# A change to a kernel

A Trainium2 kernel in raw Bass. Each change is traced through the code before it is run; then its result is given, and at the end why.

## The inputs

From the reference program:

~~~python
kernel_name = 'mk_flamingo_gated_d1_seqx_r4_4fb9d1'
~~~

The reference program's inputs, by name, type and shape:

~~~text
x: float32 [4, 1024, 256]
ctx_1024: float32 [4, 154, 256]
mask_BxS2_bk0: bool [4, 154]
g_xattn: float32 [1]
g_ffn: float32 [1]
L0_xattn_W_Q: float32 [256, 256]
L0_xattn_b_Q: float32 [256]
L0_xattn_W_K: float32 [256, 256]
L0_xattn_b_K: float32 [256]
L0_xattn_W_V: float32 [256, 256]
L0_xattn_b_V: float32 [256]
L0_xattn_W_O: float32 [256, 256]
L0_xattn_b_O: float32 [256]
L0_ffn_w_gate: int32 [768, 256]
L0_ffn_w_up: int32 [768, 256]
L0_ffn_w_down: int32 [256, 768]
~~~

## The kernel

This version passes the check below. Parts that the changes do not touch are left out, as marked.

~~~python
from contextlib import ExitStack
import concourse.bass as bass
from concourse import mybir
ALU = mybir.AluOpType
ACT = mybir.ActivationFunctionType
AX = mybir.AxisListType
F32 = mybir.dt.float32
F16 = mybir.dt.float16
I32 = mybir.dt.int32
U8 = mybir.dt.uint8
P = 128
EPS = 1e-5
WEIGHT_SCALE = 1.0 / 127.0
BATCH, SEQ, DIM = 4, 1024, 256
KEYS = 154
HEADS = 16
DH = DIM // HEADS
HIDDEN = 768
CHUNK = 512
TILES = CHUNK // P
CHUNKS = BATCH * SEQ // CHUNK
PER_BATCH = SEQ // CHUNK
DT = DIM // P
HT = HIDDEN // P
PAIRS = HEADS // 2
GROUPS = PAIRS // 2
PAIR_KEYS = 2 * KEYS
ROWS = 103
TILE_ROWS = [ROWS, ROWS, PAIR_KEYS - 2 * ROWS]
SPLIT = KEYS - ROWS
ST_PER_GROUP = 2 * len(TILE_ROWS)
ST_PER_CHUNK = GROUPS * ST_PER_GROUP
# ... lines 33 to 44 stand in the diff
    out_rows = out.rearrange("b (n p) d -> p (b n) d", p=P)
    with ExitStack() as ctx:
        def sb(name, shape, dtype=F32, stack=ctx):
            return stack.enter_context(nc.sbuf_tensor(name, shape, dtype))
        def sem(name, stack=ctx):
            return stack.enter_context(nc.semaphore(name))
        x_sb = sb("x_sb", [P, CHUNKS * TILES, DIM])
        ident = sb("ident", [P, P])
        ffn_gate = sb("ffn_gate", [P, 1])
        wi_gu = sb("wi_gu", [P, DT, 2, HIDDEN], I32)
        wi_d = sb("wi_d", [P, HT, DIM], I32)
# ... lines 56 to 61 left out
        xh = sb("xh", [P, TILES, DIM])
        xh_t = sb("xh_t", [P, DT, CHUNK])
        weights_loaded = sem("weights_loaded")
        with ExitStack() as att_stack:
            attention(nc, att_stack, sb, sem, x_rows, x_sb, ident, ffn_gate, wi_gu, wi_d, stats,
# ... lines 67 to 72 left out
def first(n):
    return isinstance(n, int) and n == 0
# ... lines 75 to 83 left out
        last = dve.bn_stats(stats[:, t, :], x_sb[:, TILES * n + t, :])
# ... lines 85 to 88 left out
        last = dve.bn_aggr(mean_var[:, t, :], stats[:, t, :])
    last.then_inc(stats_done, 1)
def normalise_rows(dve, n, x_sb, xh, mean_var, rstd, pool_step, xt_psum, normed):
# ... lines 92 to 95 left out
        last = dve.tensor_scalar(xh[:, t, :], x_sb[:, TILES * n + t, :], mean_var[:, t, 0:1],
                                 rstd[:, t:t + 1], ALU.subtract, ALU.mult)
    last.then_inc(normed, 1)
def attention(nc, st, sb, sem, x_rows, x_sb, ident, ffn_gate, wi_gu, wi_d, stats, mean_var, var_eps,
              eps, minus_half, rstd, xh, xh_t, weights_loaded, ctx_t, mask, g_xattn, g_ffn,
              w_q, b_q, w_k, b_k, w_v, b_v, w_o, b_o, w_gate_t, w_up_t, w_down_t):
    def a_sb(name, shape, dtype=F32):
        return sb(name, shape, dtype, st)
    def a_sem(name):
        return sem(name, st)
    wq = a_sb("wq", [P, DT, DIM])
    wk = a_sb("wk", [P, DT, DIM])
    wv = a_sb("wv", [P, DT, DIM])
    wo = a_sb("wo", [P, DT, DIM])
    bq = a_sb("bq", [P, DT])
    bk = a_sb("bk", [P, DT])
    bv = a_sb("bv", [P, DIM])
    bo = a_sb("bo", [P, DIM])
    gates = a_sb("gates", [P, 2])
    att_gate = a_sb("att_gate", [P, 1])
    ctx2 = a_sb("ctx2", [P, DT, BATCH, 2, KEYS])
    mask_u8 = a_sb("mask_u8", [P, BATCH, KEYS], U8)
    mask_f = a_sb("mask_f", [P, BATCH, KEYS])
    some_valid = a_sb("some_valid", [P, BATCH])
# ... lines 120 to 125 stand in the diff
    k_stack = a_sb("k_stack", [P, BATCH, PAIRS, PAIR_KEYS], F16)
    v_all = a_sb("v_all", [P, BATCH, PAIRS, 4, 2, DH])
    v_cur = a_sb("v_cur", [P, PAIRS, 4, 2, DH])
    v_mid = a_sb("v_mid", [P, DIM])
    head_rows = a_sb("head_rows", [P, 2])
    q_hi = a_sb("q_hi", [P, DT, CHUNK], F16)
    q_lo = a_sb("q_lo", [P, DT, CHUNK], F16)
    q_stack = a_sb("q_stack", [P, 2, PAIRS, CHUNK], F16)
    waiter = a_sb("waiter", [P, 1])
    neg_max = a_sb("neg_max", [P, TILES, HEADS])
    neg_max_t = a_sb("neg_max_t", [HEADS, CHUNK], F16)
    probs = a_sb("probs", [P, 2 * ST_PER_GROUP, CHUNK])
    ou = a_sb("ou", [P, 2, CHUNK])
    rec = a_sb("rec", [P, 2, TILES, 4])
    att = a_sb("att", [P, TILES, DIM])
    att_t = a_sb("att_t", [P, DT, CHUNK])
# ... lines 142 to 155 stand in the diff
    k_step = a_sem("k_step")
    k_split = a_sem("k_split")
# ... lines 158 to 163 stand in the diff
    pool_step = a_sem("pool_step")
    normed = a_sem("normed")
    residual_ready = a_sem("residual_ready")
    xt_psum = a_sem("xt_psum")
    xt_sb = a_sem("xt_sb")
    q_psum = a_sem("q_psum")
    q_hi_done = a_sem("q_hi_done")
    q_lo_done = a_sem("q_lo_done")
    q_stacked = a_sem("q_stacked")
    mx_psum = a_sem("mx_psum")
    mx_reduced = a_sem("mx_reduced")
    mxt_psum = a_sem("mxt_psum")
    mxt_sb = a_sem("mxt_sb")
    max_stacked = a_sem("max_stacked")
    st_psum = a_sem("st_psum")
    exp_done = a_sem("exp_done")
    v_ready = [a_sem(f"v_ready{g}") for g in range(GROUPS)]
    pv_psum = a_sem("pv_psum")
    pv_sb = a_sem("pv_sb")
    nt_psum = a_sem("nt_psum")
    rec_done = a_sem("rec_done")
    att_done = a_sem("att_done")
    at_psum = a_sem("at_psum")
# ... lines 187 to 228 stand in the diff
                for block_row, part in ((0, q_hi), (32, q_hi), (64, q_lo)):
                    for j in range(4):
                        sp.dma_start(q_stack[block_row:block_row + 32, parity, j:PAIRS:4, :],
                                     part[32 * j:32 * j + 32, :, :]).then_inc(q_stacked, 16)
            def stack_max(n, parity):
                sp.wait_ge(mxt_sb, n + 1)
                for r in range(2):
                    sp.dma_start(q_stack[MAX_ROW + r:MAX_ROW + r + 1, parity, :, :],
                                 neg_max_t[r:HEADS:2, :]).then_inc(max_stacked, 16)
            def next_v(c, b, g):
# ... lines 239 to 304 stand in the diff
            prepare(1)
            with pool.Fori(0, CHUNKS - 2) as c:
                prepare(c + 2)
        @block.scalar
# ... lines 309 to 327 stand in the diff
                    act.wait_ge(pv_psum, GROUPS * c + (i // ST_PER_GROUP - 1 + CREDIT["pv_psum"]))
                n = TILE_ROWS[i % 3]
                act.activation(probs[0:n, i % (2 * ST_PER_GROUP), :], st_bank[i % 2][0:n, :], ACT.Exp,
                               scale=EXP_SCALE).then_inc(exp_done, 1)
# ... lines 332 to 374 stand in the diff
            dve.sem_inc(mx_reduced, CREDIT["mx_reduced"])
            dve.sem_inc(x1_done, CREDIT["x1_done"])
            def chunk_stats(n):
# ... lines 378 to 403 stand in the diff
                    for b in range(2):
                        last = dve.tensor_scalar(k_f[:, t, 2 * half + b, :],
                                                 st_bank[half][:, b * KEYS:b * KEYS + KEYS], bk[:, t:t + 1],
                                                 some_valid[:, 2 * half + b:2 * half + b + 1], ALU.add, ALU.mult)
                    last.then_inc(k_step, 1)
                dve.wait_ge(k_step, 3 * t + 2)
# ... lines 410 to 452 stand in the diff
                if not first(n):
# ... lines 454 to 461 stand in the diff
                dve.wait_ge(at_psum, DT * c + CREDIT["at_psum"])
                dst = att[:, :, 4 * DH * g:4 * DH * (g + 1)].rearrange("q t (h d) -> q t h d", h=4)
                dve.tensor_tensor(dst, src[:, :, :, 0, :], rec[:, g % 2].unsqueeze(3).broadcast_to([P, TILES, 4, DH]),
                                  ALU.mult).then_inc(att_done, 1)
            def residual(c, u):
# ... lines 467 to 498 stand in the diff
        @block.tensor
        def _(pe):
            pe.sem_inc(pv_psum, CREDIT["pv_psum"])
            pe.sem_inc(nt_psum, CREDIT["nt_psum"])
# ... lines 503 to 562 stand in the diff
                last.then_inc(nt_psum, 1)
            def att_transposes(c, t):
                pe.wait_ge(att_done, GROUPS * c + 2 * t + 2)
# ... lines 566 to 583 stand in the diff
                        pe.wait_ge(k_step, half + 1)
                    for k in range(DT):
# ... lines 586 to 679 stand in the diff
        return sb(name, shape, dtype, st)
    def f_sem(name):
        return sem(name, st)
    w_gu = f_sb("w_gu", [P, DT, 2, HIDDEN])
    w_d = f_sb("w_d", [P, HT, DIM])
    waiter = f_sb("f_waiter", [P, 1])
    silu = f_sb("silu", [P, 2, CHUNK])
    hidden = f_sb("hidden", [P, 2, HT, CHUNK])
    out_gate = f_sb("out_gate", [P, 1])
    def bank(name):
        return st.enter_context(nc.psum_tensor(name, [P, 512], F32))
# ... lines 691 to 700 left out
    xt_sb = f_sem("f_xt_sb")
# ... lines 702 to 718 left out
            def chunk(c, parity):
                sp.wait_ge(y_done, 2 * c + (2 + Y_CREDIT))
                rows = bass.ds(TILES * c, TILES)
                sp.dma_start(out_rows[:, rows, :], x_sb[:, rows, :]).then_inc(stored, 16)
# ... lines 723 to 726 left out
            def chunk(n, parity):
                inverse_deviation(pool, n, stats_done, pool_step, var_eps, mean_var, eps, minus_half, rstd)
# ... lines 729 to 732 left out
            def chunk(c, parity):
                for t in range(DT):
                    act.wait_ge(xt_psum, DT * c + t + 1)
                    if not first(c) and t == 0:
                        act.wait_ge(up_psum, HT * c)
                    act.copy(xh_t[:, t, :], xt_bank[t][:, :]).then_inc(xt_sb, 1)
                for h in range(HT):
                    act.wait_ge(gate_psum, HT * c + h + 1)
                    if not (first(c) and h < 2):
                        act.wait_ge(hidden_done, HT * c + h - 1)
                    act.activation(silu[:, h % 2, :], gate_bank[h % 2][:, :], ACT.Silu).then_inc(silu_done, 1)
# ... lines 744 to 748 left out
            def chunk_stats(n):
                row_stats(dve, n, x_sb, stats, mean_var, stats_step, stats_done, normed, waiter)
            def chunk_norm(n):
                normalise_rows(dve, n, x_sb, xh, mean_var, rstd, pool_step, xt_psum, normed)
# ... lines 753 to 779 left out
            def x_transposes(n):
                pe.wait_ge(normed, n + 1)
                for t in range(DT):
                    if not first(n):
                        pe.wait_ge(xt_sb, DT * n)
                    for i in range(TILES):
                        last = pe.transpose(xt_bank[t][:, P * i:P * i + P], xh[:, i, P * t:P * t + P], ident[:])
                    last.then_inc(xt_psum, 1)
# ... lines 788 to 818 left out
def kernel(**inputs):
# ... lines 820 to 841 left out
    for name, value in laid_out.items():
        value = _np.ascontiguousarray(value)
        arrays[f"in_{name}_dram"] = value
        args.append(nc.dram_tensor(f"in_{name}_dram", value.shape, _mybir.dt.from_np(value.dtype), kind="ExternalInput").ap())
# ... lines 846 to 849 left out
~~~

## The check

Each version is built for the chip and then run in the instruction-level simulator with its race detector on. The run must end, and the outputs must be finite and agree with the reference within bounds. A version can fail by a data race, a semaphore race, a deadlock, NaN or inf, wrong values, a read of memory that it has not written, or a refusal by the build. The simulator fills memory that was never written with NaN and refuses most reads of bytes that still belong to an earlier tile.

## Change 1, to the kernel above

~~~diff
--- before.py
+++ after.py
@@ -33,12 +33,12 @@
 PV_PARTS = [(0, 0), (1, 1), (1, 0), (2, 1)]
 QK_SCALE = 16.0
 MASK_ROW = 3 * 32
-MAX_ROW = MASK_ROW + 1
-STACK_ROWS = MAX_ROW + 2
+MAX_ROW = P - 2
 MASK_ONE = 32768.0
 MAX_UNIT = 4096.0
 EXP_SCALE = 1.0 / (QK_SCALE * QK_SCALE * DH ** 0.5)
 STACK_DMAS = 3 * 4
+K_STACK_DMAS = 3 * 2 + BATCH + 3
 def flamingo_block(nc, x, ctx_t, mask, g_xattn, g_ffn, w_q, b_q, w_k, b_k, w_v, b_v, w_o, b_o,
                    w_gate_t, w_up_t, w_down_t, out):
     x_rows = x.rearrange("b (n p) d -> p (b n) d", p=P)
@@ -120,6 +120,7 @@
     mask_row = a_sb("mask_row", [P, BATCH, KEYS], F16)
     mask_ones = a_sb("mask_ones", [P, CHUNK], F16)
     unit_row = a_sb("unit_row", [P, KEYS], F16)
+    k_scratch = nc.dram_tensor("k_scratch", (2, DIM, BATCH * KEYS), F16).ap()
     k_f = a_sb("k_f", [P, DT, BATCH, KEYS])
     k_hi = a_sb("k_hi", [P, DT, BATCH, KEYS], F16)
     k_lo = a_sb("k_lo", [P, DT, BATCH, KEYS], F16)
@@ -142,14 +143,24 @@
     def bank(name):
         return st.enter_context(nc.psum_tensor(name, [P, 512], F32))
     work = [bank(f"work{i}") for i in range(2)]
-    mx_bank = [bank(f"mx_bank{i}") for i in range(2)]
+    mx_bank = [bank(f"mx_bank{i}") for i in range(3)]
     st_bank = [bank(f"st_bank{i}") for i in range(2)]
-    pv_bank = [bank(f"pv_bank{i}") for i in range(2)]
-    att_params = a_sem("att_params")
+    pv_bank = bank("pv_bank")
+    k_params = a_sem("k_params")
+    q_params = a_sem("q_params")
+    v_params = a_sem("v_params")
+    o_params = a_sem("o_params")
+    mask_loaded = a_sem("mask_loaded")
+    gate_params = a_sem("gate_params")
+    bv_loaded = a_sem("bv_loaded")
     x_first = a_sem("x_first")
+    x_second = a_sem("x_second")
     x_rest = a_sem("x_rest")
     pool_init = a_sem("pool_init")
+    zeroed = a_sem("zeroed")
     params_ready = a_sem("params_ready")
+    wo_ready = a_sem("wo_ready")
+    bo_ready = a_sem("bo_ready")
     gates_tanh = a_sem("gates_tanh")
     mask_step = a_sem("mask_step")
     k_psum = a_sem("k_psum")
@@ -158,6 +169,7 @@
     v_psum = a_sem("v_psum")
     v_step = a_sem("v_step")
     v_done = a_sem("v_done")
+    k_bounced = a_sem("k_bounced")
     k_stacked = a_sem("k_stacked")
     stats_done = a_sem("stats_done")
     stats_step = a_sem("stats_step")
@@ -187,42 +199,34 @@
     at_sb = a_sem("at_sb")
     o_psum = a_sem("o_psum")
     x1_done = a_sem("x1_done")
+    v_banks = [st_bank[0], st_bank[1], pv_bank]
     MX = TILES * PAIRS
-    CREDIT = {"mx_reduced": 2, "exp_done": 2, "pv_psum": 2, "pv_sb": 2, "nt_psum": 2, "at_psum": DT,
+    MX_STEPS = [0, 11, 22, MX]
+    CREDIT = {"mx_reduced": 3, "exp_done": 2, "pv_psum": 2, "pv_sb": 2, "nt_psum": 2, "at_psum": DT,
               "o_psum": 2, "x1_done": 2}
     def all_chunks(engine, chunk):
         with engine.Fori(0, BATCH - 1) as b:
             for j in range(PER_BATCH):
-                chunk(b * PER_BATCH + j, b, j, True, True)
+                chunk(b * PER_BATCH + j, b, j)
         for j in range(PER_BATCH):
-            chunk((BATCH - 1) * PER_BATCH + j, BATCH - 1, j, j < PER_BATCH - 1, False)
+            chunk((BATCH - 1) * PER_BATCH + j, BATCH - 1, j)
+    def peeled(b):
+        return isinstance(b, int)
     with nc.Block() as block:
         @block.sync
         def _(sp):
+            rows = lambda w: w.rearrange("(t p) n -> p t n", p=P)
+            keys_t = rows(ctx_t).rearrange("p t (b k) -> p t b k", b=BATCH)
+            sp.dma_start(wk[:], rows(w_k)).then_inc(k_params, 16)
+            for t in range(DT):
+                sp.dma_start(ctx2[:, t, :, 0, :], keys_t[:, t]).then_inc(k_params, 16)
+            sp.dma_start(bk[:], b_k).then_inc(k_params, 16)
             sp.dma_start(x_sb[:, 0:TILES, :], x_rows[:, 0:TILES, :]).then_inc(x_first, 16)
-            rows = lambda w: w.rearrange("(t p) n -> p t n", p=P)
-            wide = lambda b: b.rearrange("(a n) -> a n", a=1)
-            loads = [(ctx2[:, :, :, i, :], rows(ctx_t).rearrange("p t (b k) -> p t b k", b=BATCH)) for i in range(2)]
-            loads += [
-                (wq[:], rows(w_q)), (wk[:], rows(w_k)), (wv[:], rows(w_v)), (wo[:], rows(w_o)),
-                (bq[:], b_q), (bk[:], b_k),
-                (bv[:], wide(b_v).broadcast_to([P, DIM])), (bo[:], wide(b_o).broadcast_to([P, DIM])),
-                (gates[:, 0:1], wide(g_xattn).broadcast_to([P, 1])), (gates[:, 1:2], wide(g_ffn).broadcast_to([P, 1])),
-                (mask_u8[:], mask.unsqueeze(0).broadcast_to([P, BATCH, KEYS])),
-            ]
-            split = []
-            for dst, src in loads:
-                if len(dst.shape) == 4:
-                    split += [(dst[:, t], src[:, t]) for t in range(DT)]
-                else:
-                    split.append((dst, src))
-            for dst, src in split:
-                sp.dma_start(dst, src).then_inc(att_params, 16)
-            assert len(split) == PARAM_DMAS
-            sp.dma_start(x_sb[:, TILES:, :], x_rows[:, TILES:, :]).then_inc(x_rest, 16)
-            sp.dma_start(wi_gu[:, :, 0, :], rows(w_gate_t)).then_inc(weights_loaded, 16)
-            sp.dma_start(wi_gu[:, :, 1, :], rows(w_up_t)).then_inc(weights_loaded, 16)
-            sp.dma_start(wi_d[:], rows(w_down_t)).then_inc(weights_loaded, 16)
+            sp.dma_start(wq[:], rows(w_q)).then_inc(q_params, 16)
+            sp.dma_start(bq[:], b_q).then_inc(q_params, 16)
+            for t in range(DT):
+                sp.dma_start(ctx2[:, t, :, 1, :], keys_t[:, t]).then_inc(v_params, 16)
+            sp.dma_start(wv[:], rows(w_v)).then_inc(v_params, 16)
             def stack_q(n, parity):
                 sp.wait_ge(q_hi_done, DT * n + DT)
                 sp.wait_ge(q_lo_done, DT * n + DT)
@@ -239,66 +243,84 @@
                 sp.wait_ge(pv_psum, GROUPS * c + (g + 1 + CREDIT["pv_psum"]))
                 sp.dma_start(v_cur[0:ROWS, 2 * g:2 * g + 2, :, :, :],
                              v_all[0:ROWS, b + 1, 2 * g:2 * g + 2, :, :, :]).then_inc(v_ready[g], 16)
-            sp.wait_ge(pool_init, 5)
             sp.wait_ge(k_split, DT)
-            for block_row, part in ((0, k_hi), (32, k_lo), (64, k_hi)):
-                for t in range(DT):
-                    for j in range(4):
-                        for r in range(2):
-                            sp.dma_start(
-                                k_stack[block_row + DH * r:block_row + DH * r + DH, :, 4 * t + j,
-                                        r * KEYS:r * KEYS + KEYS],
-                                part[32 * j + DH * r:32 * j + DH * r + DH, t, :, :]).then_inc(k_stacked, 16)
-            sp.wait_ge(pool_init, 10)
-            for parity in range(2):
-                sp.dma_start(q_stack[MASK_ROW:MASK_ROW + 1, parity, :, :],
-                             mask_ones[0:1, :].unsqueeze(1).broadcast_to([1, PAIRS, CHUNK])).then_inc(k_stacked, 16)
+            for i, part in enumerate((k_hi, k_lo)):
+                sp.dma_start(k_scratch[i].rearrange("(t p) n -> p t n", p=P),
+                             part[:].rearrange("p t b k -> p t (b k)")).then_inc(k_bounced, 16)
+            sp.wait_ge(pool_init, 4)
+            sp.wait_ge(k_bounced, 32)
+            for block_row, i in ((0, 0), (32, 1), (64, 0)):
+                for r in range(2):
+                    row = block_row + DH * r
+                    sp.dma_start(k_stack[row:row + DH, :, :, r * KEYS:r * KEYS + KEYS],
+                                 k_scratch[i].rearrange("(a r d) (b k) -> r d b a k", r=2, d=DH, k=KEYS)[r]
+                                 ).then_inc(k_stacked, 16)
             sp.wait_ge(mask_step, 4)
             for b in range(BATCH):
-                for r in range(2):
-                    sp.dma_start(k_stack[MASK_ROW:MASK_ROW + 1, b, :, r * KEYS:r * KEYS + KEYS],
-                                 mask_row[0:1, b, :].unsqueeze(1).broadcast_to([1, PAIRS, KEYS])).then_inc(k_stacked, 16)
-                    sp.dma_start(k_stack[MAX_ROW + r:MAX_ROW + r + 1, b, :, r * KEYS:r * KEYS + KEYS],
-                                 unit_row[0:1, :].unsqueeze(1).broadcast_to([1, PAIRS, KEYS])).then_inc(k_stacked, 16)
+                sp.dma_start(k_stack[MASK_ROW:MASK_ROW + 1, b, :, :].rearrange("q a (r k) -> q (a r) k", r=2),
+                             mask_row[0:1, b, :].unsqueeze(1).broadcast_to([1, HEADS, KEYS])).then_inc(k_stacked, 16)
+            sp.wait_ge(pool_init, 8)
+            sp.wait_ge(zeroed, 1)
+            for r in range(2):
+                sp.dma_start(k_stack[MAX_ROW + r:MAX_ROW + r + 1, :, :, r * KEYS:r * KEYS + KEYS]
+                             .rearrange("q b a k -> q (b a) k"),
+                             unit_row[0:1, :].unsqueeze(1).broadcast_to([1, BATCH * PAIRS, KEYS])).then_inc(k_stacked, 16)
+            sp.dma_start(q_stack[MASK_ROW:MASK_ROW + 1, :, :, :].rearrange("q s a n -> q (s a) n"),
+                         mask_ones[0:1, :].unsqueeze(1).broadcast_to([1, 2 * PAIRS, CHUNK])).then_inc(k_stacked, 16)
             stack_q(0, 0)
+            sp.dma_start(x_sb[:, TILES:2 * TILES, :], x_rows[:, TILES:2 * TILES, :]).then_inc(x_second, 16)
+            sp.dma_start(wo[:], rows(w_o)).then_inc(o_params, 16)
             sp.wait_ge(v_step, 2 + 4)
             sp.wait_ge(v_done, 2)
             for g in range(GROUPS):
                 sp.dma_start(v_cur[0:ROWS, 2 * g:2 * g + 2, :, :, :],
                              v_all[0:ROWS, 0, 2 * g:2 * g + 2, :, :, :]).then_inc(v_ready[g], 16)
+            stack_q(1, 1)
             stack_max(0, 0)
-            def chunk(c, b, j, prepares, more_batches):
-                if prepares:
-                    stack_q(c + 1, 1 - j)
-                if j == PER_BATCH - 1 and more_batches:
+            sp.dma_start(x_sb[:, 2 * TILES:, :], x_rows[:, 2 * TILES:, :]).then_inc(x_rest, 16)
+            sp.dma_start(wi_gu[:, :, 0, :], rows(w_gate_t)).then_inc(weights_loaded, 16)
+            sp.dma_start(wi_gu[:, :, 1, :], rows(w_up_t)).then_inc(weights_loaded, 16)
+            sp.dma_start(wi_d[:], rows(w_down_t)).then_inc(weights_loaded, 16)
+            def chunk(c, b, j):
+                moves_v = j == PER_BATCH - 1 and not peeled(b)
+                if moves_v:
                     for g in range(GROUPS - 1):
                         next_v(c, b, g)
-                if prepares:
+                if not (peeled(b) and j == PER_BATCH - 1):
                     stack_max(c + 1, 1 - j)
-                if j == PER_BATCH - 1 and more_batches:
+                if moves_v:
                     next_v(c, b, GROUPS - 1)
+                if not peeled(b):
+                    stack_q(c + 2, j)
             all_chunks(sp, chunk)
             sp.wait_ge(weights_loaded, 48)
         @block.gpsimd
         def _(pool):
+            wide = lambda v: v.rearrange("(a n) -> a n", a=1)
+            pool.dma_start(mask_u8[:], mask.unsqueeze(0).broadcast_to([P, BATCH, KEYS])).then_inc(mask_loaded, 16)
+            pool.dma_start(gates[:, 0:1], wide(g_xattn).broadcast_to([P, 1])).then_inc(gate_params, 16)
+            pool.dma_start(gates[:, 1:2], wide(g_ffn).broadcast_to([P, 1])).then_inc(gate_params, 16)
+            pool.dma_start(bv[:], wide(b_v).broadcast_to([P, DIM])).then_inc(bv_loaded, 16)
+            pool.dma_start(bo[:], wide(b_o).broadcast_to([P, DIM])).then_inc(gate_params, 16)
             pool.memset(ident[:], 0.0).then_inc(pool_init, 1)
-            pool.memset(k_stack[:].rearrange("p b a k -> p (b a k)").bitcast(mybir.dt.uint32), 0).then_inc(pool_init, 1)
-            pool.memset(head_rows[:], 1.0).then_inc(pool_init, 1)
             pool.memset(minus_half[:], -0.5).then_inc(pool_init, 1)
             pool.memset(eps[:], EPS).then_inc(pool_init, 1)
-            pool.wait_ge(pool_init, 5)
+            pool.memset(k_stack[:].rearrange("p b a k -> p (b a k)").bitcast(mybir.dt.uint32), 0).then_inc(pool_init, 1)
+            pool.wait_ge(pool_init, 4)
             pool.affine_select(out=ident[:], in_=ident[:], compare_op=ALU.not_equal, fill=1.0, base=0,
                                pattern=[[-1, P]], channel_multiplier=1).then_inc(pool_init, 1)
+            pool.memset(head_rows[:], 1.0).then_inc(pool_init, 1)
+            pool.memset(unit_row[:], MAX_UNIT).then_inc(pool_init, 1)
+            pool.memset(mask_ones[:], MASK_ONE).then_inc(pool_init, 1)
+            pool.wait_ge(pool_init, 6)
             pool.affine_select(out=head_rows[:, 0:1], in_=head_rows[:, 0:1], compare_op=ALU.is_gt, fill=0.0,
                                base=SPLIT, pattern=[[0, 1]], channel_multiplier=-1).then_inc(pool_init, 1)
             pool.affine_select(out=head_rows[:, 1:2], in_=head_rows[:, 1:2], compare_op=ALU.is_ge, fill=0.0,
                                base=-SPLIT, pattern=[[0, 1]], channel_multiplier=1).then_inc(pool_init, 1)
-            pool.memset(unit_row[:], MAX_UNIT).then_inc(pool_init, 1)
-            pool.memset(mask_ones[:], MASK_ONE).then_inc(pool_init, 1)
             def prepare(n):
                 inverse_deviation(pool, n, stats_done, pool_step, var_eps, mean_var, eps, minus_half, rstd)
                 pool.wait_ge(normed, n + 1)
-                pool.wait_ge(params_ready, 5)
+                pool.wait_ge(bo_ready, 1)
                 rows_n = x_sb[:, bass.ds(TILES * n, TILES), :]
                 pool.tensor_tensor(rows_n, rows_n, bo[:].unsqueeze(1).broadcast_to([P, TILES, DIM]), ALU.add).then_inc(residual_ready, 1)
             prepare(0)
@@ -309,19 +331,20 @@
         def _(act):
             act.sem_inc(exp_done, CREDIT["exp_done"])
             act.sem_inc(pv_sb, CREDIT["pv_sb"])
-            act.wait_ge(att_params, 16 * PARAM_DMAS)
-            act.activation(att_gate[:], gates[:, 0:1], ACT.Tanh).then_inc(gates_tanh, 1)
-            act.activation(ffn_gate[:], gates[:, 1:2], ACT.Tanh).then_inc(gates_tanh, 1)
+            act.wait_ge(q_params, 32)
+            act.mul(wq[:], wq[:], QK_SCALE).then_inc(params_ready, 1)
+            act.mul(bq[:], bq[:], QK_SCALE).then_inc(params_ready, 1)
+            act.wait_ge(params_ready, 2)
             def xt_copy(n, t):
                 act.wait_ge(xt_psum, DT * n + t + 1)
                 if not first(n):
                     act.wait_ge(q_psum, DT * n)
-                act.copy(xh_t[:, t, :], work[t][:, :]).then_inc(xt_sb, 1)
+                act.copy(xh_t[:, t, :], work[1 - t][:, :]).then_inc(xt_sb, 1)
             def q_copy(n, t):
                 act.wait_ge(q_psum, DT * n + t + 1)
                 if not first(n):
                     act.wait_ge(q_stacked, 16 * STACK_DMAS * n)
-                act.activation(q_hi[:, t, :], work[t][:, :], ACT.Identity, bias=bq[:, t:t + 1]).then_inc(q_hi_done, 1)
+                act.activation(q_hi[:, t, :], work[1 - t][:, :], ACT.Identity, bias=bq[:, t:t + 1]).then_inc(q_hi_done, 1)
             def exp_tile(c, i):
                 act.wait_ge(st_psum, ST_PER_CHUNK * c + i + 1)
                 if i % ST_PER_GROUP == 0:
@@ -332,43 +355,41 @@
             def pv_copy(c, g):
                 act.wait_ge(pv_psum, GROUPS * c + (g + 1 + CREDIT["pv_psum"]))
                 act.wait_ge(nt_psum, GROUPS * c + (g - 1 + CREDIT["nt_psum"]))
-                act.copy(ou[:, g % 2, :], pv_bank[g % 2][:, :]).then_inc(pv_sb, 1)
+                act.copy(ou[:, g % 2, :], pv_bank[:, :]).then_inc(pv_sb, 1)
             def at_copy(c, t):
                 act.wait_ge(at_psum, DT * c + (t + 1 + CREDIT["at_psum"]))
                 act.wait_ge(o_psum, 2 * c + CREDIT["o_psum"])
                 act.copy(att_t[:, t, :], work[0][:, :]).then_inc(at_sb, 1)
-            act.mul(wq[:], wq[:], QK_SCALE).then_inc(params_ready, 1)
-            act.mul(bq[:], bq[:], QK_SCALE).then_inc(params_ready, 1)
-            act.wait_ge(params_ready, 5)
-            for t in range(DT):
-                xt_copy(0, t)
-            for t in range(DT):
-                q_copy(0, t)
-            def chunk(c, b, j, prepares, more_batches):
-                n = c + 1
-                exp_tile(c, 0)
-                if prepares:
-                    xt_copy(n, 0)
-                exp_tile(c, 1)
-                if prepares:
-                    xt_copy(n, 1)
-                exp_tile(c, 2)
-                if prepares:
-                    q_copy(n, 0)
-                exp_tile(c, 3)
-                exp_tile(c, 4)
-                if prepares:
-                    q_copy(n, 1)
-                exp_tile(c, 5)
+            def prepare_q(n):
+                for t in range(DT):
+                    xt_copy(n, t)
+                for t in range(DT):
+                    q_copy(n, t)
+            prepare_q(0)
+            act.wait_ge(gate_params, 48)
+            act.wait_ge(o_params, 16)
+            act.activation(att_gate[:], gates[:, 0:1], ACT.Tanh).then_inc(gates_tanh, 1)
+            act.activation(ffn_gate[:], gates[:, 1:2], ACT.Tanh).then_inc(gates_tanh, 1)
+            act.wait_ge(gates_tanh, 2)
+            act.activation(wo[:], wo[:], ACT.Copy, scale=att_gate[:, 0:1]).then_inc(wo_ready, 1)
+            act.activation(bo[:], bo[:], ACT.Copy, scale=att_gate[:, 0:1]).then_inc(bo_ready, 1)
+            prepare_q(1)
+            for i in range(ST_PER_GROUP):
+                exp_tile(0, i)
+            def chunk(c, b, j):
                 for g in range(1, GROUPS):
                     for i in range(ST_PER_GROUP):
                         exp_tile(c, ST_PER_GROUP * g + i)
                         if i == 3:
                             pv_copy(c, g - 1)
-                    if g == 3:
-                        at_copy(c, 0)
+                at_copy(c, 0)
                 pv_copy(c, GROUPS - 1)
+                if not peeled(b):
+                    prepare_q(c + 2)
                 at_copy(c, 1)
+                if not (peeled(b) and j == PER_BATCH - 1):
+                    for i in range(ST_PER_GROUP):
+                        exp_tile(c + 1, i)
             all_chunks(act, chunk)
         @block.vector
         def _(dve):
@@ -378,26 +399,19 @@
                 row_stats(dve, n, x_sb, stats, mean_var, stats_step, stats_done, normed, waiter)
             def chunk_norm(n):
                 normalise_rows(dve, n, x_sb, xh, mean_var, rstd, pool_step, xt_psum, normed)
-            dve.wait_ge(x_first, 16)
-            chunk_stats(0)
-            chunk_norm(0)
-            dve.wait_ge(att_params, 16 * PARAM_DMAS)
-            dve.tensor_scalar(wk[:], wk[:], QK_SCALE, None, ALU.mult).then_inc(params_ready, 1)
-            dve.tensor_scalar(bk[:], bk[:], QK_SCALE, None, ALU.mult).then_inc(params_ready, 1)
-            dve.wait_ge(gates_tanh, 2)
-            dve.tensor_scalar(wo[:], wo[:], att_gate[:, 0:1], None, ALU.mult).then_inc(v_step, 1)
-            dve.tensor_scalar(bo[:], bo[:], att_gate[:, 0:1], None, ALU.mult).then_inc(params_ready, 1)
-            dve.wait_ge(params_ready, 5)
+            dve.memset(q_stack[96:P, :, :, :].rearrange("p s a n -> p (s a n)").bitcast(mybir.dt.uint32), 0).then_inc(zeroed, 1)
+            dve.wait_ge(mask_loaded, 16)
             dve.tensor_copy(mask_f[:], mask_u8[:]).then_inc(mask_step, 1)
             dve.wait_ge(mask_step, 1)
             dve.tensor_reduce(some_valid[:], mask_f[:], AX.X, ALU.min).then_inc(mask_step, 1)
             dve.wait_ge(mask_step, 2)
-            dve.tensor_scalar(some_valid[:], some_valid[:], -1.0, 1.0, ALU.mult, ALU.add).then_inc(mask_step, 1)
+            dve.tensor_scalar(some_valid[:], some_valid[:], -QK_SCALE, QK_SCALE, ALU.mult, ALU.add).then_inc(mask_step, 1)
             dve.wait_ge(mask_step, 3)
             for b in range(BATCH):
-                last = dve.tensor_scalar(mask_row[:, b, :], mask_f[:, b, :], some_valid[:, b:b + 1], -MASK_ONE,
-                                         ALU.mult, ALU.mult)
+                last = dve.tensor_scalar(mask_row[:, b, :], mask_f[:, b, :], some_valid[:, b:b + 1],
+                                         -MASK_ONE / QK_SCALE, ALU.mult, ALU.mult)
             last.then_inc(mask_step, 1)
+            dve.wait_ge(k_params, 64)
             for t in range(DT):
                 for half in range(2):
                     dve.wait_ge(k_psum, 2 * t + half + 1)
@@ -410,43 +424,46 @@
                 dve.tensor_copy(k_hi[:, t], k_f[:, t]).then_inc(k_step, 1)
                 dve.wait_ge(k_step, 3 * t + 3)
                 dve.tensor_tensor(k_lo[:, t], k_f[:, t], k_hi[:, t], ALU.subtract).then_inc(k_split, 1)
+            dve.wait_ge(x_first, 16)
+            chunk_stats(0)
+            chunk_norm(0)
             def q_low(n, t):
                 dve.wait_ge(q_hi_done, DT * n + t + 1)
                 if not first(n):
                     dve.wait_ge(q_stacked, 16 * STACK_DMAS * n)
-                dve.scalar_tensor_tensor(q_lo[:, t, :], work[t][:, :], bq[:, t:t + 1], q_hi[:, t, :],
+                dve.scalar_tensor_tensor(q_lo[:, t, :], work[1 - t][:, :], bq[:, t:t + 1], q_hi[:, t, :],
                                          ALU.add, ALU.subtract).then_inc(q_lo_done, 1)
-            for t in range(DT):
-                q_low(0, t)
-            dve.wait_ge(x_rest, 16)
-            chunk_stats(1)
-            chunk_norm(1)
             dve.memset(v_all[:, :, :, :, 1, :], 1.0)
             dve.memset(v_all[96:P, :, :, 3, 0, :], 0.0).then_inc(v_step, 1)
-            dve.wait_ge(v_step, 2)
+            dve.memset(v_cur[96:P, :, :, :, :], 0.0).then_inc(zeroed, 1)
+            for t in range(DT):
+                q_low(0, t)
+            dve.memset(probs[96:P, :, :].rearrange("p s n -> p (s n)"), 0.0).then_inc(zeroed, 1)
+            dve.wait_ge(x_second, 16)
+            chunk_stats(1)
+            dve.wait_ge(v_step, 1)
             dve.wait_ge(pool_init, 10)
+            dve.wait_ge(bv_loaded, 16)
             bv_heads = bv[:].rearrange("p (a r d) -> p a r d", r=2, d=DH)
-            for b in range(BATCH):
+            def v_of_batch(b):
                 for part, (tile, r) in enumerate(PV_PARTS):
                     m = TILE_ROWS[tile]
-                    if part != 2:
-                        dve.wait_ge(v_psum, 3 * b + tile + 1)
-                    src = st_bank[tile % 2] if tile < 2 else pv_bank[0]
+                    dve.wait_ge(v_psum, 3 * b + tile + 1)
+                    src = v_banks[tile]
                     heads = src[0:m, 0:DIM].rearrange("p (a r d) -> p a r d", r=2, d=DH)[:, :, r, :]
                     dve.tensor_tensor(v_all[0:m, b, :, part, 0, :], heads, bv_heads[0:m, :, r, :],
                                       ALU.add).then_inc(v_step, 1)
                     if tile == 1:
-                        dve.wait_ge(v_step, 4 * b + part + 3)
+                        dve.wait_ge(v_step, 4 * b + part + 2)
                         both = v_all[0:m, b, :, part, :, :]
                         dve.tensor_scalar(both, both, head_rows[0:m, r:r + 1], None, ALU.mult).then_inc(v_done, 1)
-            def max_tile(n, t, p):
-                m = PAIRS * t + p
-                if m == 0:
-                    if not first(n):
-                        dve.wait_ge(mxt_psum, n)
+            def max_tile(n, m):
+                t, p = divmod(m, PAIRS)
+                if m == 0 and not first(n):
+                    dve.wait_ge(mxt_psum, n)
                 dve.wait_ge(mx_psum, MX * n + m + 1)
                 dve.tensor_reduce(neg_max[:, t, 2 * p:2 * p + 2],
-                                  mx_bank[m % 2][:, 0:PAIR_KEYS].rearrange("q (r k) -> q r k", r=2),
+                                  mx_bank[m % 3][:, 0:PAIR_KEYS].rearrange("q (r k) -> q r k", r=2),
                                   AX.X, ALU.max, negate=True).then_inc(mx_reduced, 1)
             def max_copy(n):
                 dve.wait_ge(mxt_psum, n + 1)
@@ -454,8 +471,8 @@
                     dve.wait_ge(max_stacked, 16 * 2 * n)
                 dve.tensor_scalar(neg_max_t[:, :], work[0][0:HEADS, :], 1.0 / MAX_UNIT, None,
                                   ALU.mult).then_inc(mxt_sb, 1)
-            def normalise(c, g, bank_of):
-                src = bank_of[:, :].rearrange("q (t h e d) -> q t h e d", t=TILES, h=4, e=2)
+            def normalise(c, g):
+                src = work[g % 2 if g < 2 else 1][:, :].rearrange("q (t h e d) -> q t h e d", t=TILES, h=4, e=2)
                 dve.wait_ge(nt_psum, GROUPS * c + (g + 1 + CREDIT["nt_psum"]))
                 dve.reciprocal(rec[:, g % 2], src[:, :, :, 1, 0]).then_inc(rec_done, 1)
                 dve.wait_ge(rec_done, GROUPS * c + g + 1)
@@ -467,32 +484,37 @@
                 dve.wait_ge(o_psum, 2 * c + (u + 1 + CREDIT["o_psum"]))
                 dve.wait_ge(residual_ready, c + 1)
                 rows = x_sb[:, bass.ds(TILES * c + 2 * u, 2), :]
-                dve.tensor_tensor(rows, rows, work[1 - u][:, :].rearrange("q (t d) -> q t d", t=2),
+                dve.tensor_tensor(rows, rows, work[u][:, :].rearrange("q (t d) -> q t d", t=2),
                                   ALU.add).then_inc(x1_done, 1)
-            for t in range(TILES):
-                for p in range(PAIRS):
-                    max_tile(0, t, p)
+            v_of_batch(0)
+            chunk_norm(1)
+            for b in range(1, BATCH):
+                v_of_batch(b)
+            for t in range(DT):
+                q_low(1, t)
+            for m in range(MX):
+                max_tile(0, m)
             max_copy(0)
-            def chunk(c, b, j, prepares, more_batches):
-                n = c + 1
-                if prepares:
+            dve.wait_ge(x_rest, 16)
+            def chunk(c, b, j):
+                last_chunk = peeled(b) and j == PER_BATCH - 1
+                if not peeled(b):
+                    chunk_stats(c + 2)
+                for g in range(1, GROUPS):
+                    if not last_chunk:
+                        for m in range(MX_STEPS[g - 1], MX_STEPS[g]):
+                            max_tile(c + 1, m)
+                    if g == 1 and not peeled(b):
+                        chunk_norm(c + 2)
+                    if g >= 2:
+                        normalise(c, g - 2)
+                normalise(c, 2)
+                if not last_chunk:
+                    max_copy(c + 1)
+                if not peeled(b):
                     for t in range(DT):
-                        q_low(n, t)
-                if more_batches:
-                    chunk_stats(c + 2)
-                    chunk_norm(c + 2)
-                for g in range(1, GROUPS):
-                    if prepares:
-                        for p in range(PAIRS):
-                            max_tile(n, g - 1, p)
-                    if g >= 2:
-                        normalise(c, g - 2, work[(g - 2) % 2])
-                normalise(c, 2, work[1])
-                if prepares:
-                    for p in range(PAIRS):
-                        max_tile(n, TILES - 1, p)
-                    max_copy(n)
-                normalise(c, 3, work[1])
+                        q_low(c + 2, t)
+                normalise(c, 3)
                 for u in range(2):
                     residual(c, u)
             all_chunks(dve, chunk)
@@ -503,60 +525,57 @@
             pe.sem_inc(at_psum, CREDIT["at_psum"])
             pe.sem_inc(o_psum, CREDIT["o_psum"])
             def x_transposes(n, t):
+                bank_of = work[1 - t]
                 if t == 0:
                     pe.wait_ge(normed, n + 1)
-                if isinstance(n, int) and n == 0:
-                    pass
-                else:
-                    pe.wait_ge(x1_done, 2 * n + ((2 if t == 0 else 1) - 4 + CREDIT["x1_done"]))
                 for i in range(TILES):
-                    last = pe.transpose(work[t][:, P * i:P * i + P], xh[:, i, P * t:P * t + P], ident[:])
+                    last = pe.transpose(bank_of[:, P * i:P * i + P], xh[:, i, P * t:P * t + P], ident[:])
                 last.then_inc(xt_psum, 1)
             def q_project(n, t):
                 pe.wait_ge(xt_sb, DT * n + DT)
                 for k in range(DT):
-                    last = pe.matmul(work[t][:, :], wq[:, k, P * t:P * t + P], xh_t[:, k, :],
+                    last = pe.matmul(work[1 - t][:, :], wq[:, k, P * t:P * t + P], xh_t[:, k, :],
                                      start=(k == 0), stop=(k == DT - 1))
                 last.then_inc(q_psum, 1)
-            def max_scores(n, b, parity, t, p):
-                m = PAIRS * t + p
+            def max_scores(n, b, parity, m):
+                t, p = divmod(m, PAIRS)
                 if m == 0:
                     pe.wait_ge(q_stacked, 16 * STACK_DMAS * (n + 1))
-                pe.wait_ge(mx_reduced, MX * n + (m - 1 + CREDIT["mx_reduced"]))
-                pe.matmul(mx_bank[m % 2][:, 0:PAIR_KEYS], q_stack[0:MAX_ROW, parity, p, P * t:P * t + P],
+                before = m - 3 if m >= 3 else (MX - 2, MX - 1, MX - 3)[m] - MX
+                pe.wait_ge(mx_reduced, MX * n + (before + 1 + CREDIT["mx_reduced"]))
+                pe.matmul(mx_bank[m % 3][:, 0:PAIR_KEYS], q_stack[0:MAX_ROW, parity, p, P * t:P * t + P],
                           k_stack[0:MAX_ROW, b, p, :], start=True, stop=True).then_inc(mx_psum, 1)
             def max_transposes(n):
-                pe.wait_ge(mx_reduced, MX * n + MX + CREDIT["mx_reduced"])
+                pe.wait_ge(mx_reduced, MX * n + (MX + CREDIT["mx_reduced"]))
                 for i in range(TILES):
                     last = pe.transpose(work[0][0:HEADS, P * i:P * i + P], neg_max[:, i, :], ident[:])
                 last.then_inc(mxt_psum, 1)
             def scores(c, b, parity, i):
                 if i == 0:
                     pe.wait_ge(max_stacked, 16 * 2 * (c + 1))
-                g, tile = i // ST_PER_GROUP, i % 3
-                p = i // 3
+                tile, p = i % 3, i // 3
                 m = TILE_ROWS[tile]
                 pe.wait_ge(exp_done, ST_PER_CHUNK * c + (i - 1 + CREDIT["exp_done"]))
-                pe.matmul(st_bank[i % 2][0:m, :], k_stack[0:STACK_ROWS, b, p, ROWS * tile:ROWS * tile + m],
-                          q_stack[0:STACK_ROWS, parity, p, :], start=True, stop=True).then_inc(st_psum, 1)
+                pe.matmul(st_bank[i % 2][0:m, :], k_stack[:, b, p, ROWS * tile:ROWS * tile + m],
+                          q_stack[:, parity, p, :], start=True, stop=True).then_inc(st_psum, 1)
             def values(c, b, g, second):
                 if not second:
                     pe.wait_ge(exp_done, ST_PER_CHUNK * c + (ST_PER_GROUP * (g + 1) + CREDIT["exp_done"]))
                     pe.wait_ge(v_ready[g], 16 * b + 16)
-                    pe.wait_ge(pv_sb, GROUPS * c + (g - 1 + CREDIT["pv_sb"]))
+                    pe.wait_ge(pv_sb, GROUPS * c + (g + CREDIT["pv_sb"]))
                 for p in range(2):
                     for part in (2 * second, 2 * second + 1):
                         tile, r = PV_PARTS[part]
-                        m = TILE_ROWS[tile]
                         at = 32 * (2 * p + r)
                         last = pe.matmul(
-                            pv_bank[g % 2][at:at + 32, :],
-                            v_cur[0:m, 2 * g + p, part, :, :].rearrange("k e d -> k (e d)"),
-                            probs[0:m, (ST_PER_GROUP * g + 3 * p + tile) % (2 * ST_PER_GROUP), :],
+                            pv_bank[at:at + 32, :],
+                            v_cur[:, 2 * g + p, part, :, :].rearrange("k e d -> k (e d)"),
+                            probs[:, (ST_PER_GROUP * g + 3 * p + tile) % (2 * ST_PER_GROUP), :],
                             start=not second, stop=bool(second))
                 if second:
                     last.then_inc(pv_psum, 1)
-            def norm_transposes(c, g, bank_of):
+            def norm_transposes(c, g):
+                bank_of = work[g % 2 if g < 2 else 1]
                 pe.wait_ge(pv_sb, GROUPS * c + (g + 1 + CREDIT["pv_sb"]))
                 for i in range(TILES):
                     last = pe.transpose(bank_of[:, P * i:P * i + P], ou[:, g % 2, P * i:P * i + P], ident[:])
@@ -566,18 +585,26 @@
                 for i in range(TILES):
                     last = pe.transpose(work[0][:, P * i:P * i + P], att[:, i, P * t:P * t + P], ident[:])
                 last.then_inc(at_psum, 1)
-            def out_project(c, u):
-                if u == 0:
+            def out_project(c, u, i):
+                if u == 0 and i == 0:
                     pe.wait_ge(at_sb, DT * c + DT)
-                for i in range(2):
+                for k in range(DT):
+                    q0 = P * (2 * u + i)
+                    last = pe.matmul(work[u][:, DIM * i:DIM * i + DIM], att_t[:, k, q0:q0 + P],
+                                     wo[:, k, :], start=(k == 0), stop=(k == DT - 1))
+                if i == 1:
+                    last.then_inc(o_psum, 1)
+            def v_project(b):
+                for tile in range(3):
+                    m = TILE_ROWS[tile]
+                    if b:
+                        pe.wait_ge(v_step, 1 + 4 * (b - 1) + (1, 3, 4)[tile])
+                    keys = ctx2[:, :, b, :, :].rearrange("p t r k -> p t (r k)")
                     for k in range(DT):
-                        q0 = P * (2 * u + i)
-                        last = pe.matmul(work[1 - u][:, DIM * i:DIM * i + DIM], att_t[:, k, q0:q0 + P],
-                                         wo[:, k, :], start=(k == 0), stop=(k == DT - 1))
-                last.then_inc(o_psum, 1)
-            pe.wait_ge(att_params, 16 * PARAM_DMAS)
-            pe.wait_ge(params_ready, 5)
-            pe.wait_ge(pool_init, 10)
+                        last = pe.matmul(v_banks[tile][0:m, 0:DIM], keys[:, k, ROWS * tile:ROWS * tile + m], wv[:, k, :],
+                                         start=(k == 0), stop=(k == DT - 1))
+                    last.then_inc(v_psum, 1)
+            pe.wait_ge(k_params, 64)
             for t in range(DT):
                 for half in range(2):
                     if t:
@@ -586,94 +613,85 @@
                         last = pe.matmul(st_bank[half][:, 0:PAIR_KEYS], wk[:, k, P * t:P * t + P],
                                          ctx2[:, k, 2 * half:2 * half + 2, 0, :], start=(k == 0), stop=(k == DT - 1))
                     last.then_inc(k_psum, 1)
+            pe.wait_ge(pool_init, 5)
             for t in range(DT):
                 x_transposes(0, t)
+            pe.wait_ge(params_ready, 2)
             for t in range(DT):
                 q_project(0, t)
-            pe.wait_ge(k_split, DT)
-            for b in range(BATCH):
-                for tile in range(3):
-                    m = TILE_ROWS[tile]
-                    dst = st_bank[tile % 2] if tile < 2 else pv_bank[0]
-                    if b:
-                        pe.wait_ge(v_step, 2 + 4 * (b - 1) + (1, 3, 4)[tile])
-                    keys = ctx2[:, :, b, :, :].rearrange("p t r k -> p t (r k)")
-                    for k in range(DT):
-                        last = pe.matmul(dst[0:m, 0:DIM], keys[:, k, ROWS * tile:ROWS * tile + m], wv[:, k, :],
-                                         start=(k == 0), stop=(k == DT - 1))
-                    last.then_inc(v_psum, 1)
+            pe.wait_ge(v_params, 48)
+            v_project(0)
+            pe.wait_ge(q_lo_done, DT)
+            for t in range(DT):
+                x_transposes(1, t)
+            for b in range(1, BATCH):
+                v_project(b)
+            for t in range(DT):
+                q_project(1, t)
             pe.wait_ge(k_stacked, 16 * K_STACK_DMAS)
-            for t in range(TILES):
-                for p in range(PAIRS):
-                    max_scores(0, 0, 0, t, p)
-            pe.wait_ge(q_lo_done, 1)
+            pe.wait_ge(zeroed, 3)
+            pe.wait_ge(v_step, 1 + 4 * BATCH)
+            for m in range(MX):
+                max_scores(0, 0, 0, m)
+            pe.wait_ge(q_lo_done, 2 * DT)
             max_transposes(0)
+            for i in range(ST_PER_GROUP):
+                scores(0, 0, 0, i)
             pe.wait_ge(mxt_sb, 1)
-            pe.wait_ge(q_lo_done, DT)
-            pe.wait_ge(v_step, 2 + 4 * BATCH)
-            def chunk(c, b, j, prepares, more_batches):
+            pe.wait_ge(wo_ready, 1)
+            def chunk(c, b, j):
                 n, nb, nj = c + 1, (b if j == 0 else b + 1), 1 - j
-                def maxes(t, first, last):
-                    if prepares:
-                        for p in range(first, last):
-                            max_scores(n, nb, nj, t, p)
-                scores(c, b, j, 0)
-                if prepares:
-                    x_transposes(n, 0)
-                scores(c, b, j, 1)
-                if prepares:
-                    x_transposes(n, 1)
-                scores(c, b, j, 2)
-                if prepares:
-                    q_project(n, 0)
-                scores(c, b, j, 3)
-                scores(c, b, j, 4)
-                if prepares:
-                    q_project(n, 1)
-                scores(c, b, j, 5)
+                last_chunk = peeled(b) and j == PER_BATCH - 1
                 for g in range(1, GROUPS):
                     i = ST_PER_GROUP * g
+                    m0, m1 = MX_STEPS[g - 1], MX_STEPS[g]
+                    order = list(range(m0, m1))
+                    def maxes(count):
+                        for _ in range(count):
+                            if order and not last_chunk:
+                                max_scores(n, nb, nj, order.pop(0))
                     for s in range(2):
                         scores(c, b, j, i + 2 * s)
-                        maxes(g - 1, 2 * s, 2 * s + 1)
+                        maxes(2)
                         scores(c, b, j, i + 2 * s + 1)
-                        maxes(g - 1, 2 * s + 1, 2 * s + 2)
+                        maxes(1)
                         values(c, b, g - 1, s)
                     scores(c, b, j, i + 4)
-                    maxes(g - 1, 4, 5)
+                    maxes(2)
                     scores(c, b, j, i + 5)
-                    maxes(g - 1, 5, PAIRS)
-                    if g == 2:
-                        if prepares:
-                            pe.wait_ge(q_lo_done, DT * n + 1)
-                        else:
-                            pe.wait_ge(x1_done, 2 * c + CREDIT["x1_done"])
-                        norm_transposes(c, 0, work[0])
-                    if g == 3:
-                        if prepares:
-                            pe.wait_ge(q_lo_done, DT * n + 2)
-                        norm_transposes(c, 1, work[1])
-                        att_transposes(c, 0)
-                pe.wait_ge(att_done, GROUPS * c + 2)
-                norm_transposes(c, 2, work[1])
-                maxes(TILES - 1, 0, PAIRS)
+                    maxes(MX)
+                    if g >= 2:
+                        pe.wait_ge(x1_done, 2 * c + (g - 3 + CREDIT["x1_done"]))
+                        norm_transposes(c, g - 2)
+                att_transposes(c, 0)
+                norm_transposes(c, 2)
                 values(c, b, GROUPS - 1, 0)
-                values(c, b, GROUPS - 1, 1)
-                if prepares:
+                if not last_chunk:
                     pe.wait_ge(at_sb, DT * c + 1)
                     max_transposes(n)
+                values(c, b, GROUPS - 1, 1)
                 pe.wait_ge(att_done, GROUPS * c + 3)
-                norm_transposes(c, 3, work[1])
-                if prepares:
+                if not peeled(b):
+                    x_transposes(c + 2, 0)
+                    pe.wait_ge(mxt_sb, n + 1)
+                    x_transposes(c + 2, 1)
+                    q_project(c + 2, 0)
+                    q_project(c + 2, 1)
+                    pe.wait_ge(q_lo_done, DT * (c + 2) + 1)
+                norm_transposes(c, 3)
+                if not peeled(b):
+                    pe.wait_ge(q_lo_done, DT * (c + 2) + 2)
+                elif not last_chunk:
                     pe.wait_ge(mxt_sb, n + 1)
                 else:
                     pe.wait_ge(at_sb, DT * c + 1)
                 att_transposes(c, 1)
-                out_project(c, 0)
-                out_project(c, 1)
+                for i in range(ST_PER_GROUP):
+                    if not last_chunk:
+                        scores(n, nb, nj, i)
+                    if 1 <= i <= 4:
+                        out_project(c, (i - 1) // 2, (i - 1) % 2)
             all_chunks(pe, chunk)
-PARAM_DMAS = 15
-K_STACK_DMAS = 3 * DT * 4 * 2 + 2 + 4 * BATCH
 def feed_forward(nc, st, sb, sem, out_rows, x_sb, ident, ffn_gate, wi_gu, wi_d, stats, mean_var,
                  var_eps, eps, minus_half, rstd, xh, xh_t, weights_loaded):
     def f_sb(name, shape, dtype=F32):
~~~

### Trace

1. Hunks in order.
   - Constants: MAX_ROW 97 to 126, STACK_ROWS gone, K_STACK_DMAS = 3*2+4+3 = 13.
   - New DRAM `k_scratch`.
   - PSUM: work 2, mx_bank 3, st_bank 2, pv_bank 1.
   - `att_params` is split into seven semaphores; new `zeroed`, `wo_ready`, `bo_ready`, `x_second`, `k_bounced`.
   - sync: loads reordered, k bounced through DRAM, stack_q one chunk further ahead.
   - gpsimd: broadcast loads, pool_init renumbered.
   - scalar: scales wq, bq, wo, bo; prepare_q(c+2).
   - vector: zero memsets, QK_SCALE folded into some_valid, v_of_batch, MX_STEPS.
   - tensor: three-bank max scores, K=128 scores and values, new work-bank rotation.

2. Space. PSUM is 2+3+2+1 = 8 banks of 2 KiB, exactly the eight that exist. No SBUF tensor is added, since the scratch is in DRAM.

3. Load counts. k_params: wk, two ctx2, bk = 64, awaited as 64. q_params: 32. v_params: two ctx2 plus wv = 48. gate_params: two gates plus bo = 48. k_stacked: 6 + 4 + 2 + 1 = 13, matching the constant. No printed line still names `PARAM_DMAS` or `STACK_ROWS`.

4. pool_init: ident 1, minus_half 2, eps 3, k_stack 4, ident select 5, head_rows 6, unit_row 7, mask_ones 8, selects 9 and 10. SP waits 4 before filling k_stack and 8 before unit_row; PE waits 5; DVE waits 10. Each covers its operand.

5. Is the scale right? some_valid is 16 or 0; k_f = (psum+bk)*some_valid replaces the scaled wk and bk. mask_row = mask*16*(-32768/16) = -32768, as before. wo and bo get tanh(gate) on ScalarE after `gates_tanh` 2; pool waits `bo_ready`, PE waits `wo_ready`. Same algebra.

6. k bounce. Channel 128t+32j+16r+d equals 16*(2a+r)+d with a = 4t+j, so "(a r d)" selects the bytes the old loops moved. Both scratch writes complete before reading: `sp.wait_ge(k_bounced, 32)`. Is the shape legal? Destination and source are [16, 4, 8, 154], the source with strides 616, 154, 32*616 and 1, so as written this is a four-dimension pattern. The old code split four-dimension loads over t (`if len(dst.shape) == 4`), and the new code still does so for ctx2. That hints at a builder limit, but the Trainium skill does not state one. Partitions come from dim 0 and the last dim is contiguous, which agrees with its DMA page. This remains the open risk.

7. Are all 128 rows written? q_stack: 0..95 by stack_q, 96 by mask_ones, 126 and 127 by stack_max, 97..125 by the DVE memset at `zeroed` 1. k_stack is wholly zeroed, then filled. max_scores reads 0:126, leaving out the max rows. SP waits `zeroed` 1 before writing row 96, so no memset lands late.

8. values at K=128. v_cur rows 103..127 and probs rows 96..127 are zeroed, `pe.wait_ge(zeroed, 3)`. Exp writes 103 or 102 rows; slot i%12 always holds the same tile since 12 is a multiple of 3, so row 102 of tile 2 stays zero. v_cur's DMA waits v_step 6, after its memset in DVE order. No NaN enters.

9. Removed `k_split` wait on PE: v_project(0) overwrites st_bank. PE has passed `normed` 1, and chunk_norm(0) follows the whole k loop on DVE, so the readers are finished. v_step: b=0 parts reach 2..5; PE waits 2, 4, 5 for the three banks at b=1. The self-wait 4b+part+2 is the part's own count.

10. Prologue progress. SP's v_step 6 needs v_of_batch(1), which needs v_project(1), after x_transposes(1), after `normed` 2. That needs x_second, which SP issued earlier following stack_q(0,0), and pool prepare(0), which needs bo_ready, which needs wo, issued beside x_second. No cycle. q_project(1) precedes PE's k_stacked wait; stack_q(1,1) then proceeds, and stack_max(0) follows max_copy(0).

11. Max banks. m=0 (bank 0) was last used by m=30: the wait is 32n-1 real. m=1 waits on 31; m=2 on 29; m=3 on 0. At n=0 credit 3 covers all. Steps 0, 11, 22, 32 are identical on PE and DVE, and maxes(MX) empties the list.

12. work banks, middle chunk c=2. nt(0) to work[0] waits residual(1,0); nt(1) to work[1] waits residual(1,1). att_transposes 0 waits att_done 4c+2, which also frees work[1] for nt(2). max_transposes waits at_sb 2c+1. x_transposes(4,0) to work[1] follows att_done 4c+3; (4,1) to work[0] follows mxt_sb. nt(3) waits q_lo 2*4+1, att_transposes 1 waits 2*4+2. out_project u=0 waits at_sb 2c+2; u=1 is behind att_done 4c+4. Chunk 6 uses the mxt_sb branch, chunk 7 at_sb. All are closed.

13. Single pv_bank: values(g) waits pv_sb real 4c+g, so the previous group is copied. ACT's pv_copy(g-1) sits after exp i=3; PE issues scores through i+3 before values second, so both advance. ou[g%2] reuse waits nt_psum for g-2. Group 3 is copied before prepare_q(c+2), and PE's values(3) precedes that need.

14. stack_q(c+2, j) overwrites the parity of chunk c. Its q_hi and q_lo waits follow q_project(c+2), issued after every scores(c); the skill's tensor page has matmuls complete in program order. Next_v(3) waits for values(c,3), after stack_max(c+1), so scores(c+1) is fed. The last prepared chunk is 2*2+1+2 = 7, within 8.

15. Weighing: counts, banks and values all close. The riskiest new access is the k_scratch read into k_stack, ordered by `sp.wait_ge(k_bounced, 32)`, with its four-dimension pattern the residual build risk. The forecast is a pass, with a build refusal as the main alternative.

Verdict before the run: it passes the check (chance of passing: 66 in 100).

### Result

The version passed the check.

## Why change 1 passed

A near version failed with a data race:

~~~text
RaceCondition: Single-core race (core 0)
READ(unit_row) without proper synchronization with prior op WRITE(unit_row) which is Pool instruction #17, but this READ is only synchronized with Pool instructions through #13. The current op is SDMA packets on HWDGE queue of SP (qSPDynamicHW) engines 0,1,2,3,4,5,6,7,8,9,10,11,12,13,14,15 (#22 on engine 0).
Prior Instruction I-245 :  PL Memset out=[dt.float16@unit_row_set:[[154, 128], [1, 154]]] mode=Const constant=27648  update:S[pool_init]++1
[cut]
~~~

From that version to this one:

~~~diff
--- before.py
+++ after.py
@@ -260,4 +260,6 @@
                 sp.dma_start(k_stack[MASK_ROW:MASK_ROW + 1, b, :, :].rearrange("q a (r k) -> q (a r) k", r=2),
                              mask_row[0:1, b, :].unsqueeze(1).broadcast_to([1, HEADS, KEYS])).then_inc(k_stacked, 16)
+            sp.wait_ge(pool_init, 8)
+            sp.wait_ge(zeroed, 1)
             for r in range(2):
                 sp.dma_start(k_stack[MAX_ROW + r:MAX_ROW + r + 1, :, :, r * KEYS:r * KEYS + KEYS]
~~~

The easy place to break is the order in which SP fills the constant rows of `k_stack`. The change moves `pool.memset(unit_row[:], MAX_UNIT)` and the `mask_ones` memset ahead of the two `head_rows` selects, so they are increments 7 and 8 of `pool_init` where they were 9 and 10, and it drops SP's old `sp.wait_ge(pool_init, 10)`. SP's earlier `sp.wait_ge(pool_init, 4)` covers only `ident`, `minus_half`, `eps` and the `k_stack` memset. `sp.wait_ge(pool_init, 8)` therefore has to stand before the two copies out of `unit_row` and the one out of `mask_ones`.

The near version lacks that wait. Its message names a READ(unit_row) on SP's queue, synchronized with Pool only through #13, against the memset of `unit_row`, Pool #17. #13 is likely the `k_stack` memset that count 4 covers.

The missing `sp.wait_ge(zeroed, 1)` names another pair: DVE's memset of `q_stack[96:P]` against SP's write of row 96. SP has by then already waited for `mask_step` 4, which DVE raises after that memset, so this wait may be redundant. The message does not name it, and a version lacking only that wait was not run. `mask_ones` is exposed in the same way as `unit_row`, also not named.

The rule comes from the message, and the DMA page agrees: a DMA does not wait on semaphores itself, so the issuing sequencer must wait first. The simulator's pass settles nothing about a chip.

The trace in hindsight. The forecast was right. Step 4 decided it: it counts `unit_row` as 7 and `mask_ones` as 8 and notes that SP waits 8. Step 7 adds the `zeroed` wait before row 96. Recounted: 13 stack DMAs, v_step waits 2, 4 and 5, real waits 32n-1, 32n and 32n-2 for the first three max tiles, last prepared chunk 7. The result settles step 6's doubt for this copy: the build accepted the [16, 4, 8, 154] pattern. Step 10 leans on `inverse_deviation`, which is not printed. Step 15 ranked the `k_bounced` wait as riskiest; the near run shows the `pool_init` wait also carries weight.

To carry over. When initialising memsets are reordered under one counting semaphore, recount which increment each one makes, and check that every DMA reading such a buffer is issued after a wait that reaches that count.
